# A change to a kernel

A Trainium2 kernel in raw Bass. Each change is traced through the code before it is run; then its result is given, and at the end why.

## The inputs

From the reference program:

~~~python
kernel_name = 'mk_gps_d1_gnn_r8_e2f42a'
~~~

The reference program's inputs, by name, type and shape:

~~~text
x: float32 [6250, 256]
src: int32 [200000]
dst: int32 [200000]
L0_gnn_W0: float32 [256, 256]
L0_gnn_b0: float32 [256]
L0_gnn_g0: float32 [256]
L0_gnn_beta0: float32 [256]
L0_gnn_W1: float32 [256, 256]
L0_gnn_b1: float32 [256]
L0_gnn_g1: float32 [256]
L0_gnn_beta1: float32 [256]
L0_mix_w_qkv: float32 [1536, 256]
L0_mix_w_out: float32 [256, 512]
L0_mix_b_out: float32 [256]
L0_ffn_Wr: float32 [256, 8]
L0_ffn_br: float32 [8]
L0_ffn_W1: float32 [8, 256, 512]
L0_ffn_b1: float32 [8, 512]
L0_ffn_W2: float32 [8, 512, 256]
L0_ffn_b2: float32 [8, 256]
L0_ffn_gamma: float32 [256]
L0_ffn_beta: float32 [256]
~~~

## The kernel

This version passes the check below. Parts that the changes do not touch are left out, as marked.

~~~python
from contextlib import ExitStack
import concourse.bass as bass
from concourse import mybir
F32 = mybir.dt.float32
F16 = mybir.dt.float16
BF16 = mybir.dt.bfloat16
I32 = mybir.dt.int32
U16 = mybir.dt.uint16
ALU = mybir.AluOpType
ACT = mybir.ActivationFunctionType
AX = mybir.AxisListType
P = 128
N = 6250
E = 200000
D = 256
DC = D // P
NT = 50
# ... lines 18 to 20 left out
NP = NT // 2
XW = 2 * D + 2
# ... lines 23 to 25 left out
NE, F = 8, 512
FJ = 2 * F // P
EPS = 1e-5
X_SCALE = 2048.0
CAP = float(-(-N * 5 // (4 * NE)))
LG_W = 11
W = 1 << LG_W
# ... lines 33 to 49 left out
STEPS = -(-(NCH + G - 1) // 4) * 4
NG = STEPS // 4
PB = [0, 128, 512, 1024, 1536, 2048, STEPS]
# ... lines 53 to 61 left out
WSTART = [sum(WINDOWS[:w]) for w in range(len(WINDOWS) + 1)]
assert WSTART[-1] == NT and len(WINDOWS) == ROW_WINDOWS + ROUNDS
def window_of(t):
    return next(w for w in range(len(WINDOWS)) if t < WSTART[w + 1])
def loaded(nc, ap, engine, most):
    return nc.values_load_multi_w_load_instructions(
        ap, engines=(engine,), min_val=1, max_val=most,
# ... lines 69 to 75 stand in the diff
PIECE_AT = {PB[q] // 4 - 31: q for q in range(1, len(PB) - 1)}
assert len(OUT_AT) == len(TABLE_AT) == NP and max(TABLE_AT) + 2 < NG
SPILL_AT = {n + 9: p for n, p in OUT_AT.items()}
# ... lines 79 to 85 stand in the diff
        self.eng, self.sem, self.n, self.at = eng, sem, 0, 0
    def link(self, ins):
        ins.then_inc(self.sem, 1)
        self.n += 1
        self.eng.wait_ge(self.sem, self.at + self.n)
        if not isinstance(self.at, int):
            self.eng.nop(nofuse=True)
    def loop(self, count, links, body):
        first = self.n
        with self.eng.Fori(0, count) as i:
            self.at = i * links
            body(i)
            assert self.n - first == links, self.n - first
        self.at, self.n = 0, first + count * links
# ... lines 100 to 115 left out
def gps_layer(nc, x, src, dst, w0, b0, g0, be0, w1, b1, g1, be1, wq, wkv, wo, bo,
              wr, br, fw1, fb1, fw2, fb2, ga, be, out):
    ctx = ExitStack()
    with ctx:
        def sb(name, shape, dt=F32):
            return ctx.enter_context(nc.sbuf_tensor(name, shape, dt))
        def sem(name):
            return ctx.enter_context(nc.semaphore(name))
# ... lines 124 to 130 left out
        outer = sb("outer", [P, NT * XW // 2])
        xn = sb("xn", [P, NT * D])
        tabs = sb("tabs", [P, NT * XW // 2])
# ... lines 134 to 144 left out
        small = sb("small", [P, 320])
        msc = sb("mix_small", [P, 240])
        ident = sb("ident", [P, P])
        ones = sb("ones", [P, P])
# ... lines 149 to 157 left out
        fsc = sb("product_scales", [P, 16])
        zsc = sb("z_scales", [P, 2])
        xs, res = outer[:, 0:NT * D], tabs[:, 0:NT * D]
        xtab = [b[:, :].bitcast(F16).rearrange("p (t c) -> p t c", c=XW) for b in (tabs, outer)]
        mean_acc = val[:, :].bitcast(F32)[:, 0:2 * D]
        e_src, e_dst = xn[:, 0:EC].bitcast(I32), xn[:, EC:2 * EC].bitcast(I32)
        e_t1, e_t2 = xn[:, 2 * EC:3 * EC].bitcast(I32), xn[:, 3 * EC:4 * EC].bitcast(I32)
# ... lines 165 to 172 left out
        iota_c = outer[:, 11520:12032].bitcast(F16).rearrange("p (c k) -> p c k", k=8)
        field_i = [None, ringf[:, 2 * W:3 * W].bitcast(I32), outer[:, 7616:9664].bitcast(I32)]
        fields = outer[:, 0:3456].bitcast(F16).rearrange("p (a k e) -> p a k e", a=3, e=P)
        diff = outer[:, 4352:7616].bitcast(F16).rearrange("p (a k e) -> p a k e", a=3, e=P)
        chunk_end = outer[:, 12032:12049]
        chunk_end_q = outer[:, 12052:12069]
        cell_of = outer[:, 12072:12088]
        past = outer[:, 0:4352].bitcast(F16).rearrange("p (k t) -> p k t", t=512)
        upto = ringf[:, 0:5120].bitcast(F16).rearrange("p (k g) -> p k g", g=IOTA)
        row_v = outer[:, 7616:8640].rearrange("p (b t) -> p b t", b=2)
        col_v = outer[:, 8640:9152].bitcast(F16).rearrange("p (b t) -> p b t", b=2)
        cell1 = outer[0:1, 9664:10176].bitcast(U16).rearrange("p (b t) -> p b t", b=2)
        ends = outer[0:1, 10176:10496].bitcast(U16)
        step_bank = outer[0:1, 12384:12640].bitcast(U16)
        words = outer[0:1, 12640:12704].bitcast(U16).rearrange("p (b t) -> p b t", b=2)
        xin = [outer[:, 10496 + n * 512:10496 + (n + 1) * 512] for n in range(2)]
        hot_c = ringf[:, 0:1024].bitcast(F16).rearrange("p (b c k) -> p b c k", b=2, k=8)
        hot_r = [ringf[:, 1024 + n * 256:1280 + n * 256].bitcast(F16) for n in range(6)]
        hot_r += [outer[:, 9152 + n * 256:9408 + n * 256].bitcast(F16) for n in range(2)]
        hot_r += [outer[:, 12096:12352].bitcast(F16)] + [big[:, 3328 + n * 256:3584 + n * 256].bitcast(F16) for n in range(3)]
        held = ringf[:, 2560:6144].bitcast(F16).rearrange("p (b q c r) -> p b q c r", b=2, q=GR // P, r=P)
        hkeys = tabs[:, 0:W]
        h_a, h_b = tabs[:, 2048:4096], tabs[:, 4096:6144]
        eq = tabs[:, 6144:6144 + W // 2 + 1].bitcast(F16)
        quarter = tabs[:, 7200:7200 + W // 2].bitcast(F16)
        last = tabs[:, 8224:8224 + W // 2].bitcast(F16)
        vh = tabs[:, 9248:9248 + W // 2].bitcast(F16)
        r_first, r_eq = tabs[0:1, 10272:10400], tabs[0:1, 10400:10529]
        r_len, r_full, r_end = tabs[0:1, 10529:10657], tabs[0:1, 10657:10785], tabs[0:1, 10785:10914]
        carry = small[:, 300:301]
        hk = heavy[:, 0:1]
        h_cell, h_node, h_tmp, h_part = (heavy[:, n:n + 1].bitcast(I32) for n in (1, 2, 3, 4))
        h_f = small[:, 286:298]
        h_step = small[:, 272:284]
        wkv_s = tabs[:, 2048:4096]
        wq_s = tabs[:, 4096:5120]
        wo_s = tabs[:, 5120:6144]
        kv = [tabs[:, 6144 + n * 1024:6144 + (n + 1) * 1024] for n in range(4)]
        kv_sq = [tabs[:, 0:1024], tabs[:, 1024:2048], ringf[:, 4096:5120], ringf[:, 5120:6144]]
        kv_of = kv[0]
# ... lines 213 to 219 stand in the diff
        fw1_in, fw2_in = ringf[:, 0:2048], ringf[:, 2048:4096]
        w1p = big[:, 0:2048].bitcast(F16).rearrange("p (h c) -> p h c", h=2)
        w2p = big[:, 2048:4096].bitcast(F16).rearrange("p (h c) -> p h c", h=2)
        xfp = xtab[1]
# ... lines 224 to 238 left out
        bank = [ps[:, n * 512:(n + 1) * 512] for n in range(8)]
# ... lines 240 to 264 left out
        s_edges, s_w, s_wmix = sem("edges_in"), sem("weights_in"), sem("mix_weights_in")
# ... lines 266 to 271 left out
        s_heavy, s_hcell = sem("heavy_cells"), sem("heavy_cells_written")
# ... lines 273 to 279 left out
        s_xin, s_spill = [sem("x_pair_in0"), sem("x_pair_in1")], [sem("residual_out0"), sem("residual_out1")]
# ... lines 281 to 296 left out
        s_slab = [[sem(f"slab{l}_slot{n}_in") for n in range(4)] for l in range(2)]
# ... lines 298 to 308 left out
        s_gb = [sem(f"h{l}_affine") for l in range(2)]
        s_y = [sem(f"y{l}") for l in range(2)]
        s_xf, s_ft, s_fc, s_mean, s_macc = (sem("xf"), sem("xf_transposed"), sem("xfT_copied"), sem("mean_product"),
                                            sem("rows_summed"))
        s_mb, s_lg, s_ex = sem("mean_spread"), sem("logits"), sem("router_exp")
        s_exin = sem("router_exp_in")
        s_pick, s_fw1, s_fw2, s_fvec = sem("experts_chosen"), sem("w1_in"), sem("w2_in"), sem("out_vectors_in")
        s_wmax, s_wred, s_rowmax, s_scrow, s_scall = (sem("all_weights_in"), sem("weights_reduced"), sem("maxima_in_rows"),
                                                      sem("scales_in_row"), sem("scales_everywhere"))
        s_w1h, s_w1l, s_w2t, s_w2h, s_w2l = (sem("w1_high"), sem("w1_low"), sem("w2_weighted"), sem("w2_high"), sem("w2_low"))
        s_fl, s_b2, s_xfb = sem("xfT_low"), sem("b2_row"), sem("b2_on_input")
        s_mrow, s_mcol = sem("mean_row"), sem("mean_column")
        s_resb = sem("beta_on_residual")
        s_up, s_gelu, s_hhi, s_hlo = sem("up_product"), sem("gelu"), sem("hidden_high"), sem("hidden_low")
        s_down, s_outp, s_fo = sem("down_product"), sem("ffn_product"), sem("ffn_added")
# ... lines 324 to 338 left out
        def _(sp):
# ... lines 340 to 348 left out
            for l, (w, g, b, r) in enumerate(((w0, g0, be0, b0), (w1, g1, be1, b1))):
# ... lines 350 to 370 left out
                sp.wait_ge(s_xts[n], NT // 2 * 16)
            xT_pair(0)
            xT_pair(1)
# ... lines 374 to 393 stand in the diff
                             two(xin[p % 2])).then_inc(s_spill[p % 2], 16)
            def write_table(l, p):
                sp.wait_ge(s_lo[l], p + 1)
                sp.dma_start(table[l][bass.ds(p * 2 * P, 2 * P), :].rearrange("(t p) c -> p t c", p=P),
                             xtab[l][:, bass.ds(p * 2, 2), 0:2 * D]).then_inc(s_tab[l], 16)
            q = -1
            for n in range(NG):
                if n in WLOAD_AT:
                    weights_in(WLOAD_AT[n])
# ... lines 403 to 407 left out
                if n in XIN_AT:
                    p = XIN_AT[n]
                    sp.wait_ge(s_spill[p % 2], p // 2 * 16)
# ... lines 411 to 413 left out
                if n * 4 == PB[q + 1]:
                    q += 1
                    sp.wait_ge(s_ready, q + 1)
                u = n * 4 + 3 - PB[q]
                cell, = loaded(nc, cell1[:, q % 2, u:u + 1], mybir.EngineType.SP, G + 1)
                sp.wait_ge(s_free, cell)
                sp.sem_inc(s_gate, 1)
            def load_slabs(l, p, tiles=2):
                for q in range(tiles):
                    for h in range(2):
# ... lines 424 to 426 left out
                        if isinstance(p, int) and p == 0:
# ... lines 428 to 438 left out
            for n in range(2):
                sp.wait_ge(s_held[n], 16 * sum(k % 2 == n for k in range(G // CW)))
            sp.wait_ge(s_hcell, 16)
# ... lines 442 to 447 stand in the diff
            load_slabs(0, NP - 1, 1)
            write_table(1, NP - 4)
            load_slabs(1, 0)
# ... lines 451 to 456 left out
            _, chosen = nc.values_load_multi_w_load_instructions(small[0:1, 64:66].bitcast(I32), engines=(mybir.EngineType.SP,),
                                                                 min_val=0, max_val=NE - 1)
            for k, v in enumerate(chosen):
                sp.dma_start(fw1_in[:, k * 1024:(k + 1) * 1024].rearrange("p (c f) -> p c f", c=DC),
                             fw1[bass.ds(v, 1), :, :].rearrange("o (c p) f -> p (o c) f", p=P)).then_inc(s_fw1, 16)
                sp.dma_start(small[:, 80 + 4 * k:84 + 4 * k], fb1[bass.ds(v, 1), :, :].rearrange("o p c -> p (o c)")).then_inc(s_fw1, 16)
            for k, v in enumerate(chosen):
                sp.dma_start(fw2_in[:, k * 1024:(k + 1) * 1024].rearrange("p (c f) -> p c f", c=F // P),
                             fw2[bass.ds(v, 1), :, :].rearrange("o (c p) f -> p (o c) f", p=P)).then_inc(s_fw2, 16)
# ... lines 466 to 474 left out
        def _(pool):
            ch = Chain(pool, s_pre)
            pool.memset(zero_t, 0.0).then_inc(s_zt, 1)
            pool.iota(sort[0].bitcast(I32)[:, EC:W], [[1, W - EC]], base=0, channel_multiplier=W - EC).then_inc(s_padk, 1)
# ... lines 479 to 482 left out
            pool.memset(ones[:, :], 1.0).then_inc(s_const, 1)
            pool.memset(ones_b[:, :], 1.0).then_inc(s_const, 1)
            ch.link(pool.memset(ident[:, :], 0.0))
            ch.link(pool.memset(valid[:, :], 1.0))
            ch.link(pool.memset(shift, 0.0))
            pool.affine_select(out=ident[:, :], in_=ident[:, :], compare_op=ALU.not_equal, fill=1.0, base=0,
# ... lines 489 to 493 left out
            pool.iota(sgn[:, 0:1].bitcast(I32), [[0, 1]], base=0, channel_multiplier=1).then_inc(s_const, 1)
# ... lines 495 to 505 left out
            for g in range(G):
                if g == REST_AT:
                    pool.wait_ge(s_heavy, 1)
                    pool.indirect_dma_start(rest, bass.IndirectOffsetOnAxis(ap=h_cell, axis=0), hval[:, 0:1], None).then_inc(s_hcell, 16)
                end, = loaded(nc, ends[:, g:g + 1], mybir.EngineType.Pool, STEPS)
                pool.wait_ge(s_step, end)
                pool.sem_inc(s_done, 1)
# ... lines 513 to 517 left out
            def heavy_rows(l):
                pool.wait_ge(s_tab[l], NP * 16)
                pool.indirect_dma_start(xtab[l][:, HEAVY, 0:2 * D], None, table[l],
                                        bass.IndirectOffsetOnAxis(ap=h_node, axis=0)).then_inc(s_hrow[l], 16)
# ... lines 522 to 551 left out
        def _(act):
# ... lines 553 to 606 left out
            for n in range(ROUNDS):
                to = sort[1 - home[n]]
                if n % 2 == 0:
                    d, r = 1 << n // 2, min(4 << n // 2, P)
                    for h in range(2):
                        half = slice(h * W // 2, (h + 1) * W // 2)
                        act.wait_ge(s_turned, 2 * n + 1 + h)
                        act.activation(signed(to[:, half], d, r)[0], signed(ps[:, half], d, r)[0], ACT.Copy, scale=-1.0).then_inc(s_evict, 1)
                else:
                    act.wait_ge(s_turned, 2 * n + 1)
                    act.activation(to[:, 0:W // 2], ps[:, 0:W // 2], ACT.Copy).then_inc(s_evict, 1)
# ... lines 618 to 655 left out
            def h_rows(l, p, b):
                act.wait_ge(s_h[l], p + 1)
                act.nop(nofuse=True)
                act.activation(tile(xn, p * 2, 2), bank[6 + b], ACT.Copy, scale=fsc[:, 12 + l:13 + l]).then_inc(s_hc[l], 1)
# ... lines 660 to 667 left out
            def xfT(p):
                act.wait_ge(s_ft, p + 1)
                act.activation(xfp[:, p * 2:p * 2 + 2, 0:D], two(bank[p % 4]), ACT.Copy, scale=X_SCALE).then_inc(s_fc, 1)
            for n in range(2):
                act.wait_ge(s_spill[n], sum(p % 2 == n for p in range(NP)) * 16)
# ... lines 673 to 702 left out
            for k in range(2):
                act.activation(w1p[:, 0, k * 1024:(k + 1) * 1024], fw1_in[:, k * 1024:(k + 1) * 1024], ACT.Copy,
                               scale=fsc[:, 0:1]).then_inc(s_w1h, 1)
# ... lines 706 to 709 left out
            def gelus(g, nt, before):
                w = nt * P
                for j in range(FJ):
# ... lines 713 to 717 left out
                    act.activation(hid[j % 2][:, 0:w], bank[4 + j % 4][:, 0:w], ACT.Gelu,
                                   bias=small[:, 80 + j:81 + j], scale=fsc[:, 10:11]).then_inc(s_gelu, 1)
# ... lines 720 to 725 left out
                    act.activation(hp[:, j % 4, 0, 0:w], hid[j % 2][:, 0:w], ACT.Copy, scale=fsc[:, 2:3]).then_inc(s_hhi, 1)
# ... lines 727 to 738 left out
        def _(pe):
            mm = pe.matmul
# ... lines 741 to 797 left out
            mm(bank[6][:, 0:1], shift, chunk_end[:, CH:CH + 1], start=True, stop=True).then_inc(s_firstp, 1)
            dots_to(NT)
            mm(bank[7], zeros[:, 0:P], zeros, start=False, stop=True).then_inc(s_dots, 1)
            def piece_part(q, j):
# ... lines 802 to 806 left out
                mm(bank[5][:, 0:n], diff[:, 1, j, :], past[:, j, 0:n], start=False, stop=False)
                m = mm(bank[5][:, 0:n], diff[:, 2, j, :], past[:, j, 0:n], start=False, stop=j == CH)
                if j:
                    m = mm(bank[6][0:1, 0:n], ones16, past[:, j, 0:n], start=j == 1, stop=j == CH)
# ... lines 811 to 818 left out
            for k in range(CH):
                for h, (lo, hi) in enumerate(((0, 512), (512, G))):
                    m = mm(bank[1 + h][0:1, 0:hi - lo], ones16, upto[:, k, lo:hi], start=k == 0, stop=k == CH - 1)
# ... lines 822 to 824 left out
            for n in range(NBK):
                m = mm(bank[n], zeros16[:, 0:P], zeros16[:, 0:512], start=True, stop=False, skip_group_check=True)
            m.then_inc(s_free, NBK)
            def transposes(stage_b, out_bank):
                for q in range(2 * DC):
                    m = pe.transpose(out_bank[:, q * P:(q + 1) * P], stage_b[:, q * P:(q + 1) * P], ident[:, :])
                return m
            def m_products(n):
# ... lines 833 to 836 left out
                for h in range(2):
                    pr = n * 2 + h
                    m = mm(bank[7][:, h * D:(h + 1) * D], dots_s[:, pr * P:(pr + 1) * P], wo_s[:, pr * D:(pr + 1) * D],
                           start=True, stop=True)
                m.then_inc(s_mp, 1)
            def g_products():
                pe.wait_ge(s_mc, 2)
                for c in range(DC):
                    for pr in range(PAIRS):
                        m = mm(bank[7][:, c * D:(c + 1) * D], wq_s[:, pr * D + c * P:pr * D + (c + 1) * P],
                               m_s[:, pr * D:(pr + 1) * D], start=pr == 0, stop=pr == PAIRS - 1)
                m.then_inc(s_gp, 1)
            def run_turn(n):
                pe.wait_ge(s_run, n + 1)
                if n == 0:
                    pe.wait_ge(s_conv, 5)
                    pe.transpose(bank[7][0:1, 0:P], hkeys[:, 0:1], ident[:, :])
                    m = pe.transpose(bank[7][0:1, P:2 * P], hkeys[:, W - 1:W], ident[:, :])
                elif n == 1:
                    for c in range(2):
                        m = pe.transpose(bank[7][:, 256 + c:257 + c], r_eq[:, c:c + P], ident[0:1, 0:1])
                elif n == 2:
                    m = pe.transpose(bank[7][0:1, 0:P], h_a[:, W - 1:W], ident[:, :])
                else:
# ... lines 861 to 872 stand in the diff
                        pe.wait_ge(s_sc, 3)
                        pe.wait_ge(s_w, 16 * 11)
                    else:
                        pe.wait_ge(s_oa, p)
                    pe.wait_ge(s_xtin[p % 2], 16 * (p // 2 + 1))
                for c in range(DC):
                    mm(bank[6][:, q * D:(q + 1) * D], xT[p % 2][:, (q * DC + c) * P:(q * DC + c + 1) * P],
                       g_s[:, c * D:(c + 1) * D], start=c == 0, stop=False)
                mm(bank[6][:, q * D:(q + 1) * D], ones[0:1, :], borow, start=False, stop=True).then_inc(s_op, 1)
            def banks_of_steps(at):
                if at.shape[-1] == 2:
                    at = at.bitcast(I32)
# ... lines 885 to 887 left out
            for n in range(NG):
                t0 = n * 4
                if t0 == PB[q + 1]:
                    q += 1
                    pe.wait_ge(s_ready, q + 1)
                if t0 % 16 == 0:
                    u = (t0 - PB[q]) // 8
# ... lines 895 to 897 left out
                for t in range(t0, t0 + 4):
# ... lines 899 to 902 left out
                    mm(ps[:, bass.ds(at, 512)], hot_c[:, t // 8 % 2, :, t % 8], hot_r[t % RSLOTS],
                       start=False, stop=False, skip_group_check=True).then_inc(s_step, 1)
                for first_n, piece in PIECE_AT.items():
                    if 0 <= n - first_n - 1 <= CH:
                        if n == first_n + 1:
                            pe.wait_ge(s_ready, piece)
                            pe.wait_ge(s_oa, sum(o < n for o in OUT_AT))
                        piece_part(piece, n - first_n - 1)
                if n in (M_AT, M_AT + 6):
                    m_products((n - M_AT) // 6)
                if n == M_AT + 12:
                    g_products()
                if n in (HEAVY_AT + 1, HEAVY_AT + 7, HEAVY_AT + 13, HEAVY_AT + 19):
                    run_turn((n - HEAVY_AT) // 6)
                if n == SCALES_AT - 1:
# ... lines 918 to 923 left out
            def columns(l, p, b, q, cbs):
                o = bank[(b if l == 0 else 1 - b) * 2 + q]
                for cb in cbs:
                    a = slab[(q if l == 0 else 1 - q) * 2 + cb // HALF][:, cb % HALF, :]
                    if l == 0:
                        mm(o[:, 0:D + 1], a, xtab[l][:, cb, D:2 * D + 1], start=cb == 0, stop=False)
                        m = mm(o[:, 0:D], a, xtab[l][:, cb, 0:D], start=False, stop=cb == NT - 1)
                    else:
                        m = mm(o, a, xtab[l][:, cb, 0:2 * D], start=cb == 0, stop=cb == NT - 1)
# ... lines 933 to 935 left out
            def agg_free(l, p, q):
                if not isinstance(p, int) or p >= 2:
# ... lines 938 to 943 left out
            def z_transposes(l, p, b):
                pe.wait_ge(s_z[l], p * 2 + 2)
                if not isinstance(p, int) or p >= 2:
                    pe.wait_ge(s_zl[l], p - 1)
                transposes(stage[b], bank[4 + b]).then_inc(s_zt_[l], 1)
            def product(l, p, b):
                pe.wait_ge(s_zl[l], p + 1)
                if not isinstance(p, int) or p >= 2:
                    pe.wait_ge(s_hc[l], p - 1)
                mm(bank[6 + b], ones_b[0:3, :], bparts[l][0:3, :], start=True, stop=False)
                for q in range(2):
                    for c in range(DC):
                        for x, w in PARTS:
                            m = mm(bank[6 + b][:, q * D:(q + 1) * D], xTs[b][:, x, (q * DC + c) * P:(q * DC + c + 1) * P],
                                   gwp[l][:, w, c * D:(c + 1) * D], start=False, stop=q == 1 and c == DC - 1 and x == 1)
                m.then_inc(s_h[l], 1)
            def pair(l, p, b):
# ... lines 961 to 967 stand in the diff
                pair(l, 1, 1)
                with pe.Fori(1, (NP - 1) // 2) as i:
                    for b in range(2):
# ... lines 971 to 1033 left out
            mm(bank[4][0:1, 0:D], valid[:, :], tile(xn, LAST), start=False, stop=True).then_inc(s_mean, 1)
# ... lines 1035 to 1043 left out
            mm(bank[6][:, 0:NE], ones[0:1, :], br_s[:, :], start=False, stop=True).then_inc(s_lg, 1)
# ... lines 1045 to 1087 left out
        def _(dve):
# ... lines 1089 to 1179 left out
            for k in range(1, LG_W + 1):
# ... lines 1181 to 1186 left out
                if k == LG_W - 1:
                    for h in range(2):
                        part = sort[cur][:, h * W // 2:(h + 1) * W // 2]
# ... lines 1190 to 1194 left out
            for n in range(ROUNDS):
                assert cur == home[n]
                to = sort[1 - cur]
# ... lines 1198 to 1229 left out
            dve.tensor_scalar(sort[1 - cur].bitcast(I32), ki, GR - 1, None, op0=ALU.bitwise_and).then_inc(s_dec, 1)
            dve.tensor_scalar(field_i[2], ki, CELL_SH, 1023, op0=ALU.arith_shift_right, op1=ALU.bitwise_and).then_inc(s_dec, 1)
            dve.tensor_scalar(field_i[1], ki, KC_SH, P - 1, op0=ALU.arith_shift_right, op1=ALU.bitwise_and).then_inc(s_dec, 1)
# ... lines 1233 to 1257 left out
            def piece_rows(q):
# ... lines 1259 to 1268 left out
                with nc.allow_low_precision(reason="whole numbers below 2 ** 16"):
                    dve.tensor_reduce(words[:, q % 2, 0:n // 8], eights, axis=AX.X, op=ALU.add).then_inc(s_ready, 1)
# ... lines 1271 to 1297 left out
            def runs(n):
# ... lines 1299 to 1308 left out
                elif n == 2:
# ... lines 1310 to 1314 left out
                elif n == 3:
# ... lines 1316 to 1318 left out
                else:
# ... lines 1320 to 1324 left out
                    dve.tensor_reduce(heavy[:, 5:6], h_b, axis=AX.X, op=ALU.add)
# ... lines 1326 to 1328 left out
                    link(dve.tensor_reduce(hk, h_a, axis=AX.X, op=ALU.max))
                    hki, h_n, h_g, h_c = hk.bitcast(I32), small[:, 284:285], small[:, 285:286], small[:, 298:299]
                    link(dve.tensor_scalar(h_tmp, hki, CELL_SH, 1023, op0=ALU.arith_shift_right, op1=ALU.bitwise_and))
                    link(dve.tensor_copy(h_n, h_tmp))
                    link(dve.tensor_scalar(h_f, h_step, h_n, None, op0=ALU.is_le))
                    link(dve.tensor_reduce(h_g, h_f, axis=AX.X, op=ALU.add))
                    link(dve.tensor_copy(h_cell, h_g))
                    link(dve.tensor_scalar(h_cell, h_cell, 2 + 2 * CB_SH, None, op0=ALU.logical_shift_left))
                    link(dve.tensor_scalar(h_tmp, hki, GR - P, CB_SH, op0=ALU.bitwise_and, op1=ALU.logical_shift_left))
                    link(dve.scalar_tensor_tensor(h_cell, hki, P - 1, h_cell, op0=ALU.bitwise_and, op1=ALU.bitwise_or))
                    link(dve.tensor_tensor(h_cell, h_cell, h_tmp, op=ALU.bitwise_or))
                    link(dve.tensor_tensor(h_cell, h_cell, h_part, op=ALU.bitwise_or))
                    link(dve.scalar_tensor_tensor(h_n, h_g, float(-NCB), h_n, op0=ALU.mult, op1=ALU.add))
                    link(dve.tensor_scalar(h_tmp, hki, KC_SH, P - 1, op0=ALU.arith_shift_right, op1=ALU.bitwise_and))
                    link(dve.tensor_copy(h_c, h_tmp))
                    link(dve.scalar_tensor_tensor(h_n, h_n, float(P), h_c, op0=ALU.mult, op1=ALU.add))
# ... lines 1345 to 1351 stand in the diff
                link(dve.memset(unscale_c[:, 0:1], 1.0 / X_SCALE))
                dve.sem_inc(s_sc, 1)
                for l in range(2):
                    gwv = gw[l].rearrange("p (c e) -> p c e", c=DC)
                    link(dve.tensor_reduce(small[:, 0:DC], gwv, axis=AX.X, op=ALU.add))
                    link(dve.tensor_reduce(small[:, DC:DC + 1], brow[l], axis=AX.X, op=ALU.add))
# ... lines 1358 to 1360 left out
                    link(dve.tensor_reduce(small[:, 47 + l:48 + l], gw[l], axis=AX.X, op=ALU.max, apply_absolute_value=True))
                link(dve.tensor_reduce(small[:, 40:41], gvec[0][0], axis=AX.X, op=ALU.max, apply_absolute_value=True))
                link(dve.tensor_reduce(small[:, 41:42], gvec[0][1], axis=AX.X, op=ALU.max, apply_absolute_value=True))
                link(dve.scalar_tensor_tensor(small[:, 40:41], small[:, 40:41], 16.0, small[:, 41:42], op0=ALU.mult, op1=ALU.add))
                link(dve.tensor_scalar(small[:, 40:41], small[:, 40:41], 2.0 ** -60, 2.0 ** 60, op0=ALU.max, op1=ALU.min))
                bits = small[:, 42:43].bitcast(I32)
                link(dve.tensor_scalar(bits, small[:, 40:41].bitcast(I32), 0x7F800000, None, op0=ALU.bitwise_and))
# ... lines 1368 to 1393 stand in the diff
                part = [kv_of[:, n * P:(n + 1) * P].bitcast(BF16) for n in range(3)]
                gwt = kv_of[:, 512:1024].bitcast(F16).rearrange("p (h c) -> p h c", h=2)
                for l in range(2):
                    link(dve.tensor_scalar(gwt[:, 0, :], gw[l], fsc[:, 3 + l:4 + l], None, op0=ALU.mult))
                    link(dve.scalar_tensor_tensor(gwt[:, 1, :], gw[l], fsc[:, 3 + l:4 + l], gwt[:, 0, :], op0=ALU.mult, op1=ALU.subtract))
                    link(dve.tensor_copy(gwp[l], gwt))
                    link(dve.tensor_scalar(brow[l], brow[l], fsc[:, 14 + l:15 + l], None, op0=ALU.mult))
                    for n in range(3):
                        link(dve.tensor_copy(part[n], brow[l]))
                        if n < 2:
                            link(dve.tensor_tensor(brow[l], brow[l], part[n], op=ALU.subtract))
                    for n in reversed(range(3)):
                        link(dve.tensor_copy(bparts[l][0:n + 1, :].rearrange("p (t d) -> p t d", t=2),
                                             part[n][0:n + 1, :].unsqueeze(1).to_broadcast([n + 1, 2, D])))
                dve.memset(uinv[:, NT - 1:NT], 0.0)
                dve.sem_inc(s_sc, 1)
# ... lines 1410 to 1413 left out
            def table0(p):
                if p == 0:
                    dve.memset(xtab[0][:, :, 2 * D:XW], 1.0)
                rows = two(tile(xn, p * 2, 2))
                link(dve.tensor_scalar(xtab[0][:, p * 2:p * 2 + 2, 0:D], rows, scale_c[:, 0:1], None, op0=ALU.mult))
                dve.scalar_tensor_tensor(xtab[0][:, p * 2:p * 2 + 2, D:2 * D], rows, scale_c[:, 0:1],
                                         xtab[0][:, p * 2:p * 2 + 2, 0:D], op0=ALU.mult, op1=ALU.subtract).then_inc(s_lo[0], 1)
            def beside_steps(n):
# ... lines 1422 to 1426 left out
                if n == M_AT - 1:
                    dots_diagonal()
                if n in (M_AT + 5, M_AT + 11):
                    m_copy((n - M_AT) // 6)
                if n == M_AT + 17:
# ... lines 1432 to 1439 stand in the diff
                    mixed(OUT_AT[n - 7])
                if n in TABLE_AT:
                    table0(TABLE_AT[n])
            q = 0
            for t in range(STEPS):
                if t % 4 == 0:
                    if t == PB[q + 1]:
                        q += 1
                    beside_steps(t // 4)
                u = t - PB[q]
# ... lines 1450 to 1459 left out
            def table_low(l, p):
                dve.wait_ge(s_hi, p + 1)
                dve.nop(nofuse=True)
                dve.scalar_tensor_tensor(xtab[l][:, bass.ds(p * 2, 2), D:2 * D], two(tile(xn, p * 2, 2)), scale_c[:, l:l + 1],
                                         xtab[l][:, bass.ds(p * 2, 2), 0:D], op0=ALU.mult, op1=ALU.subtract).then_inc(s_lo[l], 1)
            for n in range(2):
# ... lines 1466 to 1472 stand in the diff
                if not isinstance(p, int) or p >= 2:
                    dve.wait_ge(s_zt_[l], p - 1)
                elif l == 1:
# ... lines 1476 to 1531 left out
            def xfT_low(p):
                dve.wait_ge(s_fc, p + 1)
                dve.scalar_tensor_tensor(xfp[:, p * 2:p * 2 + 2, D:2 * D], two(bank[p % 4]), X_SCALE,
                                         xfp[:, p * 2:p * 2 + 2, 0:D], op0=ALU.mult, op1=ALU.subtract).then_inc(s_fl, 1)
            for l in range(2):
# ... lines 1537 to 1539 left out
                def layer(p, b):
# ... lines 1541 to 1543 left out
                    if isinstance(p, int) and p == NP - 1:
                        dve.tensor_copy(stage[b][:, D:2 * D], tile(xn, NT - 1)).then_inc(s_z[l], 1)
                    else:
                        z_tile(l, p, b, 1)
                    outcome(l, p - 1, 1 - b)
# ... lines 1549 to 1555 stand in the diff
                    for b in range(2):
                        layer(i * 2 + b, b)
                    assert ch.n - first == 2 * links, (ch.n - first, links)
                ch.at, ch.n = 0, first + ((NP - 1) // 2 - 1) * 2 * links
# ... lines 1560 to 1571 left out
            for c in range(DC):
                ins = dve.tensor_scalar(mean_s[:, c * P:(c + 1) * P], ones[:, :], bank[5 + 2 * c][:, 0:1], None, op0=ALU.mult)
# ... lines 1574 to 1576 left out
            def softmax(src_ap, dst_ap, n):
                link(dve.tensor_reduce(one, src_ap, axis=AX.X, op=ALU.max))
# ... lines 1579 to 1581 left out
                link(dve.tensor_reduce(one, e8, axis=AX.X, op=ALU.add))
# ... lines 1583 to 1585 left out
            softmax(bank[6][:, 0:NE], c8, 1)
            link(dve.tensor_scalar(o8, c8, float(N), 1e-30, op0=ALU.mult, op1=ALU.max))
# ... lines 1588 to 1591 left out
            for k in range(2):
                top = small[:, 62 + k:63 + k]
                link(dve.tensor_reduce(top, c8, axis=AX.X, op=ALU.max))
                link(dve.tensor_scalar(o8, c8, top, -100.0, op0=ALU.is_equal, op1=ALU.mult))
                link(dve.tensor_tensor(o8, o8, iota_b[:, 0:NE], op=ALU.add))
                link(dve.tensor_reduce(small[:, 66 + k:67 + k], o8, axis=AX.X, op=ALU.min))
                link(dve.tensor_scalar(small[:, 66 + k:67 + k], small[:, 66 + k:67 + k], 100.0, None, op0=ALU.add))
                link(dve.tensor_copy(small[:, 64 + k:65 + k].bitcast(I32), small[:, 66 + k:67 + k]))
                if k == 0:
                    link(dve.tensor_scalar(p8, iota_b[:, 0:NE], small[:, 66:67], 4.0, op0=ALU.is_equal, op1=ALU.mult))
                    link(dve.tensor_tensor(c8, c8, p8, op=ALU.subtract))
            dve.sem_inc(s_pick, 1)
            dve.tensor_scalar(w8, ones[:, 0:NE], small[:, 63:64], small[:, 62:63], op0=ALU.mult, op1=ALU.subtract).then_inc(s_exin, 1)
# ... lines 1605 to 1615 left out
            for k in range(2):
                cols = slice(k * 1024, (k + 1) * 1024)
                dve.tensor_scalar(fw2_in[:, cols], fw2_in[:, cols], tw[k], fsc[:, 1:2], op0=ALU.mult, op1=ALU.mult).then_inc(s_w2t, 1)
# ... lines 1619 to 1676 left out
def kernel(**inputs):
# ... lines 1678 to 1689 left out
    def row(name):
# ... lines 1691 to 1707 left out
~~~

## The check

Each version is built for the chip and then run in the instruction-level simulator with its race detector on. The run must end, and the outputs must be finite and agree with the reference within bounds. A version can fail by a data race, a semaphore race, a deadlock, NaN or inf, wrong values, a read of memory that it has not written, or a refusal by the build. The simulator fills memory that was never written with NaN and refuses most reads of bytes that still belong to an earlier tile.

## Change 1, to the kernel above

~~~diff
--- before.py
+++ after.py
@@ -69,7 +69,7 @@
         skip_runtime_bounds_check_because="one plus a cell's number, or a count of steps: both from the staircase")[1]
 def windows_before(w):
     return sum(n > 0 for n in WINDOWS[:w])
-M_AT, HEAVY_AT, WMAX_AT, SCALES_AT = 2, 26, 60, 132
+M_AT, HEAVY_AT, SCALES_AT = 2, 26, 132
 OUT_AT = {**{140 + 8 * i: i for i in range(10)}, **{260 + 8 * i: 10 + i for i in range(11)},
           **{388 + 8 * i: 21 + i for i in range(4)}}
 TABLE_AT = {424 + 5 * i: i for i in range(NP)}
@@ -79,7 +79,7 @@
 XIN_AT = {n + 13: p + 2 for n, p in OUT_AT.items() if p + 2 < NP}
 XT_AT = {n + 4: p + 2 for n, p in OUT_AT.items() if p + 2 < NP}
 WRITE_AT = {n + 2: p for n, p in TABLE_AT.items()}
-WLOAD_AT = {HEAVY_AT + 26: 0, **{WMAX_AT + 10 * k + 2: k + 1 for k in range(4)}}
+WLOAD_AT = {PB[-2] // 4 + 2 + 2 * n: n for n in range(3)}
 REST_AT = 200
 class Chain:
     def __init__(self, eng, sem):
@@ -213,7 +213,8 @@
         m_s = tabs[:, 10240:11264]
         dots_s = tabs[:, 11264:11776]
         zeros = tabs[:, 11776:12288]
-        fw_all = tabs[:, 2048:6144]
+        fw_part = [outer[:, n * 2048:(n + 1) * 2048] for n in range(6)]
+        fw_max = small[:, 286:294]
         g_s = big[:, 0:512]
         gw = [big[:, 512:1024], big[:, 1024:1536]]
         gvec = [(big[:, 1536:1792], big[:, 1792:2048]), (big[:, 2048:2304], big[:, 2304:2560])]
@@ -374,20 +375,16 @@
             sp.dma_start(gab, ga.to_broadcast([P, D])).then_inc(s_fvec, 16)
             sp.dma_start(beb, be.to_broadcast([P, D])).then_inc(s_fvec, 16)
             def weights_in(n):
-                if n == 0:
-                    sp.wait_ge(s_heavy, 1)
+                if n >= 6:
+                    sp.wait_ge(s_wred, n - 4)
+                to = fw_part[n % 6]
+                e = slice(n % 4 * (NE // 4), (n % 4 + 1) * (NE // 4))
+                if n < 4:
+                    sp.dma_start(to.rearrange("p (c f) -> p c f", f=F), fw1[e, :, :].rearrange("e (c p) f -> p (e c) f", p=P)).then_inc(s_wmax, 16)
+                elif n < 8:
+                    sp.dma_start(to.rearrange("p (c f) -> p c f", f=D), fw2[e, :, :].rearrange("e (c p) f -> p (e c) f", p=P)).then_inc(s_wmax, 16)
                 else:
-                    sp.wait_ge(s_wred, n)
-                h = slice(n % 2 * (NE // 2), (n % 2 + 1) * (NE // 2))
-                if n < 2:
-                    sp.dma_start(fw_all.rearrange("p (c f) -> p c f", f=F),
-                                 fw1[h, :, :].rearrange("e (c p) f -> p (e c) f", p=P)).then_inc(s_wmax, 16)
-                elif n < 4:
-                    sp.dma_start(fw_all.rearrange("p (c f) -> p c f", f=D),
-                                 fw2[h, :, :].rearrange("e (c p) f -> p (e c) f", p=P)).then_inc(s_wmax, 16)
-                else:
-                    sp.dma_start(fw_all[:, 0:NE * F // P].rearrange("p (e c) -> p e c", e=NE),
-                                 fb1.rearrange("e p c -> p e c")).then_inc(s_wmax, 16)
+                    sp.dma_start(to[:, 0:NE * F // P].rearrange("p (e c) -> p e c", e=NE), fb1.rearrange("e p c -> p e c")).then_inc(s_wmax, 16)
             def spill_pair(p):
                 sp.wait_ge(s_oa, p + 1)
                 sp.dma_start(spill[p * 2 * P:(p + 1) * 2 * P, :].rearrange("(t p) d -> p t d", p=P),
@@ -442,6 +439,11 @@
             sp.wait_ge(s_step, STEPS)
             for p in range(3):
                 load_slabs(0, p)
+                if p == 0:
+                    for n in range(2):
+                        sp.wait_ge(s_spill[n], sum(k % 2 == n for k in range(NP)) * 16)
+                    for n in range(3, 9):
+                        weights_in(n)
             with sp.Fori(3, NP - 1) as p:
                 load_slabs(0, p)
                 write_table(1, p - 3)
@@ -861,12 +863,22 @@
                     m = pe.transpose(bank[7][:, 0:1], r_end[:, 0:P], ident[0:1, 0:1])
                 m.then_inc(s_runt, 1)
             def weight_scales():
-                pe.wait_ge(s_wred, 5)
-                for n in range(5):
-                    m = mm(bank[6 + n // 3][0:1, n % 3 * P:(n % 3 + 1) * P], small[:, 44 + n:45 + n], ident[:, :], start=True, stop=True)
+                pe.wait_ge(s_wred, 1)
+                for n in range(2):
+                    m = mm(bank[7][0:1, n * P:(n + 1) * P], small[:, 47 + n:48 + n], ident[:, :], start=True, stop=True)
                 m.then_inc(s_rowmax, 1)
                 pe.wait_ge(s_scrow, 1)
-                mm(bank[5][:, 0:10], ones[0:1, :], fsc[0:1, 0:10], start=True, stop=True).then_inc(s_scall, 1)
+                mm(bank[5][:, 0:2], ones[0:1, :], fsc[0:1, 3:5], start=True, stop=True)
+                mm(bank[5][:, 2:4], ones[0:1, :], fsc[0:1, 8:10], start=True, stop=True).then_inc(s_scall, 1)
+            def expert_maxima():
+                pe.wait_ge(s_wred, 11)
+                for n in range(3):
+                    m = mm(bank[7][0:1, n * P:(n + 1) * P], small[:, 44 + n:45 + n], ident[:, :], start=True, stop=True)
+                m.then_inc(s_rowmax, 1)
+            def expert_scales():
+                pe.wait_ge(s_scrow, 2)
+                mm(bank[7][:, 384:387], ones[0:1, :], fsc[0:1, 0:3], start=True, stop=True)
+                mm(bank[7][:, 387:390], ones[0:1, :], fsc[0:1, 5:8], start=True, stop=True).then_inc(s_scall, 1)
             def out_product(p, q):
                 if q == 0:
                     if p == 0:
@@ -961,7 +973,12 @@
                 dense(l, p, b, 0, 0)
                 dense(l, p, b, 0, 1)
                 z_transposes(l, p - 1, 1 - b)
+                first = l == 0 and isinstance(p, int)
+                if first:
+                    expert_maxima()
                 dense(l, p, b, 1, 0)
+                if first:
+                    expert_scales()
                 product(l, p - 1, 1 - b)
                 dense(l, p, b, 1, 1)
             def middle(l):
@@ -1345,7 +1362,33 @@
                     dve.tensor_copy(h_node, h_n).then_inc(s_heavy, 1)
             def weights_max(n):
                 dve.wait_ge(s_wmax, 16 * (n + 1))
-                dve.tensor_reduce(small[:, 304 + n:305 + n], fw_all, axis=AX.X, op=ALU.max, apply_absolute_value=True).then_inc(s_wred, 1)
+                if n < 8:
+                    part, to = fw_part[n % 6], fw_max[:, n:n + 1]
+                else:
+                    part, to = fw_part[n % 6][:, 0:NE * F // P], small[:, 46:47]
+                dve.tensor_reduce(to, part, axis=AX.X, op=ALU.max, apply_absolute_value=True).then_inc(s_wred, 1)
+            def scale_rows(mx, to, back):
+                link(dve.tensor_scalar(mx, mx, 2.0 ** -30, 2.0 ** 60, op0=ALU.max, op1=ALU.min))
+                mxi = mx.bitcast(I32)
+                link(dve.tensor_scalar(mxi, mxi, 0x7F800000, None, op0=ALU.bitwise_and))
+                link(dve.tensor_scalar(to.bitcast(I32), mxi, -1.0, float(268 << 23), op0=ALU.mult, op1=ALU.add))
+                dve.tensor_scalar(back.bitcast(I32), mxi, -float(14 << 23), None, op0=ALU.add).then_inc(s_scrow, 1)
+            def row_maxima(mx, count):
+                link(dve.tensor_reduce(mx, bank[7][0:1, 0:count * P].rearrange("o (n p) -> o n p", p=P), axis=AX.X, op=ALU.max))
+            def expert_maxima():
+                dve.wait_ge(s_wred, 10)
+                dve.tensor_reduce(small[:, 44:46], fw_max.rearrange("p (n h) -> p n h", h=4), axis=AX.X, op=ALU.max).then_inc(s_wred, 1)
+                dve.wait_ge(s_rowmax, 2)
+                mx = small[0:1, 308:311]
+                row_maxima(mx, 3)
+                link(dve.scalar_tensor_tensor(mx[:, 2:3], mx[:, 0:1], 256.0, mx[:, 2:3], op0=ALU.mult, op1=ALU.add))
+                scale_rows(mx, fsc[0:1, 0:3], fsc[0:1, 5:8])
+            def expert_scales():
+                dve.wait_ge(s_scall, 2)
+                dve.tensor_copy(fsc[:, 0:3], bank[7][:, 384:387])
+                link(dve.tensor_copy(fsc[:, 5:8], bank[7][:, 387:390]))
+                dve.tensor_scalar(fsc[:, 10:11], fsc[:, 5:6], 1.0 / X_SCALE, None, op0=ALU.mult)
+                link(dve.tensor_tensor(fsc[:, 11:12], fsc[:, 6:7], fsc[:, 7:8], op=ALU.mult))
             def weight_scales():
                 dve.wait_ge(s_w, 16 * 11)
                 dve.memset(scale_c[:, 0:1], X_SCALE)
@@ -1368,26 +1411,14 @@
                 link(dve.tensor_scalar(scale_c[:, 1:2].bitcast(I32), bits, -1.0, float(268 << 23), op0=ALU.mult, op1=ALU.add))
                 link(dve.tensor_scalar(unscale_c[:, 1:2].bitcast(I32), bits, -float(14 << 23), None, op0=ALU.add))
                 dve.sem_inc(s_sc, 1)
-                dve.wait_ge(s_wmax, 16 * 5)
-                link(dve.tensor_reduce(small[:, 46:47], fw_all[:, 0:NE * F // P], axis=AX.X, op=ALU.max, apply_absolute_value=True))
-                dve.wait_ge(s_wred, 4)
-                dve.tensor_reduce(small[:, 44:46], small[:, 304:308].rearrange("p (n h) -> p n h", h=2), axis=AX.X,
-                                  op=ALU.max).then_inc(s_wred, 1)
+                dve.sem_inc(s_wred, 1)
                 dve.wait_ge(s_rowmax, 1)
-                mx = small[0:1, 308:313]
-                for n, (row, count) in enumerate(((bank[6], 3), (bank[7], 2))):
-                    link(dve.tensor_reduce(mx[:, 3 * n:3 * n + count], row[0:1, 0:count * P].rearrange("o (n p) -> o n p", p=P),
-                                           axis=AX.X, op=ALU.max))
-                link(dve.scalar_tensor_tensor(mx[:, 2:3], mx[:, 0:1], 256.0, mx[:, 2:3], op0=ALU.mult, op1=ALU.add))
-                link(dve.tensor_scalar(mx, mx, 2.0 ** -30, 2.0 ** 60, op0=ALU.max, op1=ALU.min))
-                mxi = mx.bitcast(I32)
-                link(dve.tensor_scalar(mxi, mxi, 0x7F800000, None, op0=ALU.bitwise_and))
-                link(dve.tensor_scalar(fsc[0:1, 0:5].bitcast(I32), mxi, -1.0, float(268 << 23), op0=ALU.mult, op1=ALU.add))
-                dve.tensor_scalar(fsc[0:1, 5:10].bitcast(I32), mxi, -float(14 << 23), None, op0=ALU.add).then_inc(s_scrow, 1)
+                mx = small[0:1, 311:313]
+                row_maxima(mx, 2)
+                scale_rows(mx, fsc[0:1, 3:5], fsc[0:1, 8:10])
                 dve.wait_ge(s_scall, 1)
-                link(dve.tensor_copy(fsc[:, 0:10], bank[5][:, 0:10]))
-                link(dve.tensor_scalar(fsc[:, 10:11], fsc[:, 5:6], 1.0 / X_SCALE, None, op0=ALU.mult))
-                link(dve.tensor_tensor(fsc[:, 11:12], fsc[:, 6:7], fsc[:, 7:8], op=ALU.mult))
+                dve.tensor_copy(fsc[:, 3:5], bank[5][:, 0:2])
+                link(dve.tensor_copy(fsc[:, 8:10], bank[5][:, 2:4]))
                 link(dve.tensor_scalar(zsc[:, :], scale_c[:, :], 0.5, None, op0=ALU.mult))
                 link(dve.scalar_tensor_tensor(fsc[:, 12:14], unscale_c[:, :], 2.0, fsc[:, 8:10], op0=ALU.mult, op1=ALU.mult))
                 link(dve.tensor_tensor(fsc[:, 14:16], zsc[:, :], fsc[:, 3:5], op=ALU.mult))
@@ -1432,8 +1463,6 @@
                     g_copy()
                 if n >= HEAVY_AT and (n - HEAVY_AT) % 6 == 0 and n <= HEAVY_AT + 24:
                     runs((n - HEAVY_AT) // 6)
-                if n >= WMAX_AT and (n - WMAX_AT) % 10 == 0 and n < WMAX_AT + 40:
-                    weights_max((n - WMAX_AT) // 10)
                 if n == SCALES_AT:
                     weight_scales()
                 if n - 7 in OUT_AT:
@@ -1466,7 +1495,8 @@
                 dve.wait_ge(s_spill[n], sum(p % 2 == n for p in range(NP)) * 16)
             dve.wait_ge(s_step, STEPS)
             dve.wait_ge(s_cell, G)
-            dve.memset(xtab[1][:, :, 2 * D:XW], 1.0)
+            for n in range(6):
+                weights_max(n)
             def z_tile(l, p, b, q):
                 t = p * 2 + q
                 dve.wait_ge(s_half[l], t * 2 + 2)
@@ -1549,7 +1579,13 @@
                 links = 2 * 3 + 2 if l == 0 else 2 + 4 + 2
                 z_tile(l, 0, 0, 0)
                 z_tile(l, 0, 0, 1)
+                if l == 0:
+                    for n in range(6, 9):
+                        weights_max(n)
+                    expert_maxima()
                 layer(1, 1)
+                if l == 0:
+                    expert_scales()
                 first = ch.n
                 with dve.Fori(1, (NP - 1) // 2) as i:
                     ch.at = (i - 1) * (2 * links)
~~~

### Trace

**1. The diff in order.**
- Constants: `WMAX_AT` is gone. `WLOAD_AT = {PB[-2] // 4 + 2 + 2 * n: n for n in range(3)}` gives {514: 0, 516: 1, 518: 2}.
- Buffers: `fw_all` (in `tabs`) becomes six `fw_part` slots of 2048 columns in `outer`. `fw_max` is `small[:, 286:294]`.
- SP: `weights_in` now has nine loads on the one semaphore `s_wmax`, and waits `s_wred` only for n >= 6. Loads 3 to 8 are issued after `load_slabs(0, 0)`.
- PE: `weight_scales` is split. `expert_maxima` and `expert_scales` use bank 7 in `pair` when `l == 0` and `p` is an int.
- DVE: `weights_max`, `scale_rows`, `row_maxima`, `expert_maxima`, `expert_scales`; `dve.sem_inc(s_wred, 1)`; the call at `WMAX_AT` is gone. The memset of `xtab[1][:, :, 2 * D:XW]` is replaced by six `weights_max` calls.

**2. Space and shapes.** `outer` has 50 * 514 / 2 = 12850 columns, and six slots need 12288, so they fit. Loads 0 to 3 hold 2 experts * 2 chunks * 512 = 2048 columns. Loads 4 to 7 hold 2 * 4 * 256 = 2048. Load 8 fills 32 columns, and `weights_max(8)` reads only those 32. The nine reductions write `small` 286 to 293 and column 46. `h_f` (286:298) belongs to `runs`, finished by step 50 while the first reduction comes after all steps.

**3. Do loads 0 to 2 overwrite live data?** They fill `outer` 0:6144, which overlaps `past` (0:4352) and part of `diff` (4352:7616). The last entry of `PIECE_AT` is 2048 / 4 - 31 = 481, and its parts run at n = 482 onwards, up to the chunk count. Their result becomes `words` of the last piece, whose reduction raises `s_ready`. SP passes `sp.wait_ge(s_ready, q + 1)` at n = 512, before load 0 at 514. The last reads of `past` and `diff` therefore precede the load through that wait.

**4. Loads 3 to 5.** Slots 3 to 5 cover 6144:12288, which holds among others the rest of `diff`, `row_v`, `col_v`, the `outer` members of `hot_r`, `cell1`, `ends`, `xin` and `iota_c`. SP first passes `sp.wait_ge(s_step, STEPS)`, so the one-hot operands are consumed. It also passes both full counts of `s_spill`, which free `xin`. Pool reads `ends` through `loaded`; SP has waited for both `s_held` totals, and the evictions that feed them follow Pool's `s_done`, although their waits are left out. `step_bank` and `words` lie above 12288 and are untouched.

**5. Slot reuse and the counts of `s_wred`.** `weight_scales` adds 1, and `weights_max(0)` makes it 2. Load 6 waits for n - 4 = 2, so slot 0 has been read; load 7 waits for 3 and load 8 for 4. After nine reductions the value is 10, which is what DVE's `expert_maxima` waits for, and its own reduction makes 11, which PE waits for. These values agree, and all the increments come from DVE.

**6. What does a wait on `s_wmax` prove?** The load side is `.then_inc(s_wmax, 16)` for every n. The reading side is `dve.wait_ge(s_wmax, 16 * (n + 1))`, followed by a reduction of `fw_part[n % 6]`. In the old code load n waited for `s_wred` at n, so at most one load was in flight.

Now loads 0, 1 and 2 are issued at 514, 516 and 518 with no wait on an earlier load's completion. The waits between them (`s_free` and, in `write_table`, `s_lo[0]`, with `s_ready` before them) do not concern the weight loads. Loads 3, 4 and 5 follow with no wait on `s_wmax` either.

DVE's first wait is for 16. Load 0 might have posted 15 engine increments while load 1 has posted one; the sum is 16 and DVE reads slot 0 with one engine's share missing. The Trainium skill's DMA page describes this case: the sixteen engines finish independently, completion is not FIFO per issuing engine, and two DMAs in flight sharing a semaphore let the later one fill the earlier one's count.

**7. Could something else close it?** DVE first waits for `s_step` at STEPS and `s_cell` at G. Those cover PE steps and evictions, not the completion of a weight load. Loads 0 to 2 would normally have landed by then, but nothing orders that. Loads 3, 4 and 5 are worse: each is 1 MiB, issued back to back after SP's own wait on `s_step`, while DVE waits for 64, 80 and 96. The wait for 64 can be met by increments of loads 3, 4 and 5 mixed. Only 96 is a total over what can have been issued at that point, because load 6 needs `s_wred` at 2. Even there, load 6 may be out once `weights_max(0)` is done, so 96 can also be reached with load 6's share. The suspicion stands: different increments can meet the wait. The other printed streams use a semaphore per parity or slot (`s_xin`, `s_spill`, `s_slab`) or wait for a total (`s_w` at 16 * 11).

**8. Deadlock.** Loads 6 to 8 need `weights_max(0..2)`, which DVE runs before `z_tile(0, 0, 0, 0)` and which need only loads already issued. Slabs of pair 0 are requested before these loads, so PE can fill the first dense products. PE's `expert_maxima` needs `s_wred` 11, reached before `layer(1, 1)`. PE's `expert_scales` needs `s_scrow` 2, reached with `s_rowmax` 2. No cycle appears.

**9. PSUM.** In pair 1 of layer 0 the dense outputs use banks 2 and 3, the transposes bank 4 and `product(0, 0, 0)` bank 6, so bank 7 is free. PE writes 384:390 only after DVE has read 0:384 (`s_scrow` 2). `product(0, 1, 1)` writes bank 7 only after `s_zl` 2, which DVE raises after its copies in `expert_scales`. This closes. The tail lines of the PE stage are left out.

**10. The removed memset.** For `l == 1`, `columns` reads `xtab[l][:, cb, 0:2 * D]` only, and `xfp` is written in 0:2D. No printed line reads the ones of `xtab[1]`. Layer 0's writes of `xtab[1]` follow DVE's wait for `s_wred` 10, by which time the slots have been read.

**11. Weighing.** Space, slot reuse, bank 7 and the wait cycle hold. The fault is the shared `s_wmax` with up to six loads in flight and intermediate thresholds, present on every schedule as an unordered wait. A detector should report it as a semaphore race at the first `weights_max`; the stale read of a slot is the same fault seen as data. The forecast is a semaphore race.

Verdict before the run: it fails with a semaphore race (chance of passing: 14 in 100).

### Result

The version failed with a semaphore race.

~~~text
SemaphoreRace: DVE (I-42262) waits for semaphore $222 all_weights_in >= 16, which can be met by SP (I-2939) (incremented it to 16) and also by SP (I-2963) (incremented it to 48): on hardware the wait may pass after either.
~~~

## Trying a fix

Steps 6 and 7 found it: DVE's wait for 16 on `all_weights_in` can be met by SP's increment to 16 or the one to 48, loads 0 and 2. Waiting for whole batches, 96 and then 144, counts every issued load and needs no new semaphore.

~~~diff
--- before.py
+++ after.py
@@ -1362,5 +1362,6 @@
                     dve.tensor_copy(h_node, h_n).then_inc(s_heavy, 1)
             def weights_max(n):
-                dve.wait_ge(s_wmax, 16 * (n + 1))
+                if n % 6 == 0:
+                    dve.wait_ge(s_wmax, 16 * min(n + 6, 9))
                 if n < 8:
                     part, to = fw_part[n % 6], fw_max[:, n:n + 1]
~~~

Load 6 needs `s_wred` at 2, so only loads 0 to 5 can supply the 96 before the first reduction; 144 is the total of all nine. SP issues loads 3 to 5 before it waits for load 6, so no cycle arises. Reductions 1 to 5 and 7 to 8 follow in DVE order. The remaining risk is a second fault in the moved buffers or the split scales, whose neighbours are partly left out. Chance of passing: 77 in 100.

The patched version passed the check.

The run confirms that totals close the race, for the checker; nothing was run on a chip. The patch cures the fault with more order than needed: `weights_max(0)` now waits for loads 1 to 5 too, and `weights_max(6)` for loads 7 and 8, so reductions within a batch no longer overlap its loads. The loads in flight stay. That the increment to 48 is load 2's is likely, not printed.

## Why change 1 failed

The skill's DMA page says that up to 16 engines finish independently, and that a later load in flight on the same semaphore can fill an earlier load's count. So a wait proves a landing only if every load that it does not count is ordered after the wait or after the increments that the wait counts; a total over all loads that may have been issued meets this. Before the change, each load after load 0 waited for `s_wred` at its own number, so one load was in flight. On a chip, a wait passed early may leave part of a slot stale and a maximum wrong; not run.

The trace in hindsight. Step 6 decided it.

Step 7 is false in "Only 96 is a total over what can have been issued at that point". In the failing version `s_wred` can be 6 before `weights_max(5)`, so loads 6, 7 and 8 (needing 2, 3 and 4) may all be out; its next sentence corrects this for load 6 alone. There only 144, the last wait, is a total. In the patched version 96 is one too, because it is waited for before `weights_max(0)`, when `s_wred` cannot have reached 2.

Step 11's "up to six loads in flight" is too low for the same reason: `s_wred` at 4 takes three passed waits, the last for 48, and loads 0 to 5 can supply 48 increments with none of them complete, so all nine loads may be in flight.

Step 2's "finished by step 50" names the wrong unit: `runs` ends at n = 50, a group of four steps, so at t = 200; the order it argues from still holds.

Steps 4 and 9 leaned on left-out lines: the waits behind the evictions, and where DVE raises `s_zl`. The patched version keeps those accesses and passed, which settles them for the checker. No second fault showed.

To carry over. When a change lets several DMA loads be in flight where one was before, check whether they share a completion semaphore and whether any wait can be met by a load that it does not count. Such a load is harmless only if it is ordered after the wait or after the increments that the wait counts.
